# Placement of the sync engine's per-trip completion waits in the general edge and node passes, and the count that the vector engine awaits in the gated edge pass

A Trainium2 kernel in raw Bass, reviewed for correctness before it was run.

## The reference

~~~python
import numpy as np
import jax
import jax.numpy as jnp
def _softmax(x, axis=-1):
    return jax.nn.softmax(x, axis=axis)
def _gelu(x):
    return jax.nn.gelu(x, approximate=True)
def _silu(x):
    return jax.nn.silu(x)
def _sigmoid(x):
    return jax.nn.sigmoid(x)
def _layernorm(x, axis=-1, eps=1e-05):
    m = jnp.mean(x, axis=axis, keepdims=True)
    v = jnp.var(x, axis=axis, keepdims=True)
    return (x - m) / jnp.sqrt(v + eps)
def _scatter_add(tgt, idx, src, axis=0):
    return tgt.at[idx].add(src)
def _segment_sum(src, seg, n):
    return jax.ops.segment_sum(src, seg, n)
kernel_name = 'mk_gnn_preln_d4_gnn_r64_eba649'
def setup_inputs(seed: int=0):
    np.random.seed(seed)
    _w = jnp.asarray
    def _rec_inputs():
        import jax
        import jax.numpy as jnp
        _gk = jax.random.key(seed)
        x = -0.0003713 + 1 * jax.random.normal(jax.random.fold_in(_gk, 1), (100000, 128), jnp.float32)
        src = jax.random.randint(jax.random.fold_in(_gk, 2), (50000,), 0, 100000, jnp.int32)
        dst = jax.random.randint(jax.random.fold_in(_gk, 3), (50000,), 0, 100000, jnp.int32)
        _o = jnp.argsort(dst, stable=True)
        src = src[_o]
        dst = dst[_o]
        edge_weight = jax.random.uniform(jax.random.fold_in(_gk, 13), (50000,), jnp.float32, 0.0, 1)
        return (x, src, dst, edge_weight)
    x, src, dst, edge_weight = _rec_inputs()
    def _L0_gnn_setup():
        import jax, jax.numpy as jnp
        import numpy as np
        N_NODES = 100000
        IN_DIM = 128
        H_DIM = 128
        N_EDGES = 25000
        key = jax.random.key(seed)
        k1, k2, k3, k4, k5 = jax.random.split(key, 5)
        h = jax.random.normal(k1, (N_NODES, IN_DIM), dtype=jnp.float32)
        edge_src = jax.random.randint(k2, (N_EDGES,), 0, N_NODES, dtype=jnp.int64)
        edge_dst = jax.random.randint(k3, (N_EDGES,), 0, N_NODES, dtype=jnp.int64)
        bound = 1.0 / np.sqrt(IN_DIM)
        W = jax.random.uniform(k4, (H_DIM, IN_DIM), minval=-bound, maxval=bound, dtype=jnp.float32)
        b = jax.random.uniform(k5, (H_DIM,), minval=-bound, maxval=bound, dtype=jnp.float32)
        return {'h': h, 'edge_src': edge_src, 'edge_dst': edge_dst, 'W': W, 'b': b}
    _L0_gnn_all = _L0_gnn_setup()
    _L0_gnn_in = {k: v for k, v in _L0_gnn_all.items() if k in ('W', 'b')}
    del _L0_gnn_all
    def _L1_gnn_setup():
        import jax, jax.numpy as jnp
        import numpy as np
        N_NODES = 100000
        N_EDGES = 9375
        DIM = 128
        key = jax.random.key(seed)
        k = jax.random.split(key, 6)
        h = jax.random.normal(k[0], (N_NODES, DIM), dtype=jnp.float32)
        edge_index = jax.random.randint(k[1], (2, N_EDGES), 0, N_NODES, dtype=jnp.int64)
        s = 1.0 / np.sqrt(DIM)
        W_self = jax.random.normal(k[2], (DIM, DIM), dtype=jnp.float32) * s
        b_self = jax.random.normal(k[3], (DIM,), dtype=jnp.float32) * s
        W_nei = jax.random.normal(k[4], (DIM, DIM), dtype=jnp.float32) * s
        b_nei = jax.random.normal(k[5], (DIM,), dtype=jnp.float32) * s
        return {'h': h, 'edge_index': edge_index, 'W_self': W_self, 'b_self': b_self, 'W_nei': W_nei, 'b_nei': b_nei}
    _L1_gnn_all = _L1_gnn_setup()
    _L1_gnn_in = {k: v for k, v in _L1_gnn_all.items() if k in ('W_self', 'b_self', 'W_nei', 'b_nei')}
    del _L1_gnn_all
    def _L2_gnn_setup():
        import jax, jax.numpy as jnp
        import numpy as np
        N_NODES = 100000
        N_EDGES = 25000
        EMB = 128
        key = jax.random.key(seed)
        k1, k2, k3, k4, k5, k6 = jax.random.split(key, 6)
        embeddings = jax.random.normal(k1, (N_NODES, EMB), dtype=jnp.float32)
        edge_row = jax.random.randint(k2, (N_EDGES,), 0, N_NODES, dtype=jnp.int32)
        edge_col = jax.random.randint(k3, (N_EDGES,), 0, N_NODES, dtype=jnp.int32)
        edge_val = jax.random.uniform(k4, (N_EDGES,), dtype=jnp.float32)
        W1 = jax.random.normal(k5, (EMB, EMB), dtype=jnp.float32) * (1.0 / np.sqrt(EMB))
        W2 = jax.random.normal(k6, (EMB, EMB), dtype=jnp.float32) * (1.0 / np.sqrt(EMB))
        return {'embeddings': embeddings, 'edge_row': edge_row, 'edge_col': edge_col, 'edge_val': edge_val, 'W1': W1, 'W2': W2}
    _L2_gnn_all = _L2_gnn_setup()
    _L2_gnn_in = {k: v for k, v in _L2_gnn_all.items() if k in ('W1', 'W2')}
    del _L2_gnn_all
    def _L3_gnn_setup():
        import jax, jax.numpy as jnp
        import numpy as np
        N, E, D = (100000, 9375, 128)
        key = jax.random.key(seed)
        ks = jax.random.split(key, 6)
        s = 1.0 / np.sqrt(D)
        return {'h': jax.random.normal(ks[0], (N, D), dtype=jnp.float32), 'edge_index': jax.random.randint(ks[1], (2, E), 0, N, dtype=jnp.int64), 'Wg': jax.random.normal(ks[2], (2 * D, D), dtype=jnp.float32) * s, 'bg': jnp.zeros((D,), dtype=jnp.float32), 'Ws': jax.random.normal(ks[3], (D, D), dtype=jnp.float32) * s, 'bs': jnp.zeros((D,), dtype=jnp.float32), 'Wr': jax.random.normal(ks[4], (D, D), dtype=jnp.float32) * s, 'br': jnp.zeros((D,), dtype=jnp.float32)}
    _L3_gnn_all = _L3_gnn_setup()
    _L3_gnn_in = {k: v for k, v in _L3_gnn_all.items() if k in ('Wg', 'bg', 'Ws', 'bs', 'Wr', 'br')}
    del _L3_gnn_all
    return {'x': x, 'src': src, 'dst': dst, 'edge_weight': edge_weight, 'L0_gnn_W': _L0_gnn_in['W'], 'L0_gnn_b': _L0_gnn_in['b'], 'L1_gnn_W_self': _L1_gnn_in['W_self'], 'L1_gnn_b_self': _L1_gnn_in['b_self'], 'L1_gnn_W_nei': _L1_gnn_in['W_nei'], 'L1_gnn_b_nei': _L1_gnn_in['b_nei'], 'L2_gnn_W1': _L2_gnn_in['W1'], 'L2_gnn_W2': _L2_gnn_in['W2'], 'L3_gnn_Wg': _L3_gnn_in['Wg'], 'L3_gnn_bg': _L3_gnn_in['bg'], 'L3_gnn_Ws': _L3_gnn_in['Ws'], 'L3_gnn_bs': _L3_gnn_in['bs'], 'L3_gnn_Wr': _L3_gnn_in['Wr'], 'L3_gnn_br': _L3_gnn_in['br']}
def reference(x, src, dst, edge_weight, L0_gnn_W, L0_gnn_b, L1_gnn_W_self, L1_gnn_b_self, L1_gnn_W_nei, L1_gnn_b_nei, L2_gnn_W1, L2_gnn_W2, L3_gnn_Wg, L3_gnn_bg, L3_gnn_Ws, L3_gnn_bs, L3_gnn_Wr, L3_gnn_br):
    import jax
    import jax.numpy as jnp
    def _L0_gnn_ref(h, edge_src, edge_dst, W, b):
        import jax, jax.numpy as jnp
        import numpy as np
        N_NODES = 100000
        IN_DIM = 128
        H_DIM = 128
        N_EDGES = 25000
        agg = jax.ops.segment_sum(h[edge_src], edge_dst, num_segments=N_NODES)
        return agg @ W.T + b
    def _L1_gnn_ref(h, edge_index, W_self, b_self, W_nei, b_nei):
        import jax, jax.numpy as jnp
        import numpy as np
        N_NODES = 100000
        N_EDGES = 9375
        DIM = 128
        src, dst = (edge_index[0], edge_index[1])
        n = h.shape[0]
        msgs = h[src]
        agg = jax.ops.segment_sum(msgs, dst, num_segments=n)
        deg = jax.ops.segment_sum(jnp.ones_like(dst, dtype=h.dtype), dst, num_segments=n)
        deg = jnp.clip(deg, 1.0, None)[:, None]
        mean = agg / deg
        out = h @ W_self.T + b_self + mean @ W_nei.T + b_nei
        return jax.nn.relu(out)
    def _L2_gnn_ref(embeddings, edge_row, edge_col, edge_val, W1, W2):
        import jax, jax.numpy as jnp
        import numpy as np
        N_NODES = 100000
        N_EDGES = 25000
        EMB = 128
        gathered = embeddings[edge_col] * edge_val[:, None]
        relevant = jax.ops.segment_sum(gathered, edge_row, num_segments=N_NODES)
        non_interactive = relevant @ W1
        interactive = relevant * embeddings @ W2
        return non_interactive + interactive
    def _L3_gnn_ref(h, edge_index, Wg, bg, Ws, bs, Wr, br):
        import jax, jax.numpy as jnp
        import numpy as np
        N, E, D = (100000, 9375, 128)
        send, rec = (edge_index[0], edge_index[1])
        h_rec = h[rec]
        h_send = h[send]
        gate_in = h_rec @ Wg[:h.shape[1]] + h_send @ Wg[h.shape[1]:] + bg
        eta = jax.nn.sigmoid(gate_in)
        h_messages = eta * (h_send @ Ws + bs)
        h_agg = jax.ops.segment_sum(h_messages, rec, num_segments=h.shape[0])
        return h @ Wr + br + h_agg
    edge_index = jnp.stack([src, dst])
    h = jnp.maximum(_layernorm(x, axis=-1), 0.0)
    x = x + _L0_gnn_ref(h, src, dst, L0_gnn_W, L0_gnn_b)
    h = jnp.maximum(_layernorm(x, axis=-1), 0.0)
    x = x + _L1_gnn_ref(h, edge_index, L1_gnn_W_self, L1_gnn_b_self, L1_gnn_W_nei, L1_gnn_b_nei)
    h = jnp.maximum(_layernorm(x, axis=-1), 0.0)
    x = x + _L2_gnn_ref(h, src, dst, edge_weight, L2_gnn_W1, L2_gnn_W2)
    h = jnp.maximum(_layernorm(x, axis=-1), 0.0)
    x = x + _L3_gnn_ref(h, edge_index, L3_gnn_Wg, L3_gnn_bg, L3_gnn_Ws, L3_gnn_bs, L3_gnn_Wr, L3_gnn_br)
    return x
_drawn_inputs = setup_inputs
def setup_inputs(seed=0):
    import zlib
    import numpy as np
    out = dict(_drawn_inputs(seed))
    spreads = {'L3_gnn_bg': (0.0, 0.8), 'L3_gnn_bs': (0.0, 0.307), 'L3_gnn_br': (0.0, 0.1)}
    factors = {}
    for name, (base, spread) in spreads.items():
        noise = np.random.default_rng([zlib.crc32(name.encode()), seed]).standard_normal(out[name].shape)
        drawn = base * np.exp(spread * noise) if base else spread * noise
        out[name] = jnp.asarray(drawn.astype(out[name].dtype))
    for name, factor in factors.items():
        out[name] = (out[name] * factor).astype(out[name].dtype)
    return out
~~~

## The kernel before

This version passed the check below.

Parts that the change does not touch are left out, as marked.

~~~python
from contextlib import ExitStack
import numpy as np
import concourse.bass as bass
from concourse import mybir
F32 = mybir.dt.float32
BF16 = mybir.dt.bfloat16
I32 = mybir.dt.int32
ALU = mybir.AluOpType
ACT = mybir.ActivationFunctionType
AX = mybir.AxisListType
P = 128
NODES = 100000
EDGES = 50000
EPS = 1e-5
WIN = 160
NW = 4
BATCH = WIN * NW
NT = BATCH // P
BATCHES = -(-NODES // BATCH)
PADDED = BATCHES * BATCH
TAIL = NODES - (BATCHES - 1) * BATCH
CAP = 125
EROWS = EDGES // CAP
COLS = 400
HALO = CAP
SPAN = COLS + 2 * HALO
WINDOWS = 640
GROUPS = WINDOWS // P
HI = WINDOWS // 32
SLOTS = 4
ROW = P + 3
INV, NMEAN, NMI = P, P + 1, P + 2
PARAMS = 20
SRC, DST, LOC, DEG, EWT = 0, 4, 8, 12, 16
TILES = EDGES // CAP
TRASH = PADDED
SUM = P + 1
NOWHERE = -4096.0
def settle(eng, moved):
    eng.sem_inc(moved, 1)
class Batch:
    def __init__(self, i, c):
# ... lines 43 to 52 left out
    def real(self):
        return not isinstance(self.n, int) or 0 <= self.n < BATCHES
class Event:
    def __init__(self, sem, layers, moved):
        self.sem, self.layers, self.moved = sem, layers, moved
    def wait(self, eng, layer, b):
        if not b.before:
            base = BATCHES * sum(l < layer for l in self.layers)
            eng.wait_ge(self.sem, base + b.n + 1)
            if eng.engine == mybir.EngineType.SP and not isinstance(b.n, int):
                settle(eng, self.moved)
class Landed:
    def __init__(self, sems, per, moved):
        self.sems, self.per, self.moved = sems, per, moved
    def wait(self, eng, layer, b):
        if not b.before:
            laps = len(range(b.slot, BATCHES, SLOTS))
            base = sum(v for l, v in self.per.items() if l < layer) * laps
            eng.wait_ge(self.sems[b.slot], base + self.per[layer] * (b.lap + 1))
            if eng.engine == mybir.EngineType.SP and not isinstance(b.n, int):
                settle(eng, self.moved)
    def all(self, eng, layer):
        for s in range(SLOTS):
            last = Batch(0, range(s, BATCHES, SLOTS)[-1])
            last.slot, last.lap = s, last.n // SLOTS
            self.wait(eng, layer, last)
def steps(eng, depth, body):
    first = -(-depth // SLOTS) + 1
    last = (BATCHES - 1) // SLOTS
    for i in range(first):
        for u in range(SLOTS):
            body(Batch(i, u))
    with eng.Fori(first, last) as i:
        for u in range(SLOTS):
            body(Batch(i, u))
    for t in range(last * SLOTS, BATCHES + depth):
        body(Batch(t // SLOTS, t % SLOTS))
def build(nc, x, src, dst, edge_weight, W0, b0, W_self, b_self, W_nei, b_nei, W1, W2,
# ... lines 91 to 93 left out
    with ctx:
        def sem(name):
            return ctx.enter_context(nc.semaphore(name))
        def sb(name, shape, dt=F32, of=ctx):
            return of.enter_context(nc.sbuf_tensor(name, shape, dt))
        def dram(name, shape, dt=F32):
            return nc.dram_tensor(name, shape, dt, kind="Internal").ap()
# ... lines 101 to 106 left out
        iota_pair = sb("iota_pair", [P, NW, 2 * P])
        params = sb("params", [P, BATCHES + 3, PARAMS], I32)
        flag = sb("flag", [1, 1], I32)
        g_earlier = sb("g_earlier", [CAP, CAP])
# ... lines 111 to 214 left out
        ps_e = ctx.enter_context(nc.psum_tensor("ps_e", [P, 1024], F32))
        ps_t = ctx.enter_context(nc.psum_tensor("ps_t", [P, 1024], F32))
        ps_o = ctx.enter_context(nc.psum_tensor("ps_o", [P, 2, 1024], F32))
        joined = sem("joined")
        moved = sem("moved")
        ALL = (0, 1, 3)
        def ev(name, layers=ALL):
            return Event(sem(name), [l for l in layers if l in ALL], moved)
        def landed(name, per):
            return Landed([sem(f"{name}{s}") for s in range(SLOTS)], {l: v for l, v in per.items() if l in ALL}, moved)
        ep_in = landed("ep_in", {l: 16 for l in ALL})
        gathered = landed("gathered", {0: 64, 1: 64, 2: 64, 3: 128})
# ... lines 227 to 260 left out
        g_zeroed = sem("g_zeroed")
        g_added = sem("g_added")
        g_diagd = sem("g_diagd")
        g_keys = sem("g_keys")
# ... lines 265 to 269 left out
        g_gate = sem("g_gate")
        g_eta = sem("g_eta")
        g_msgd = sem("g_msgd")
        g_comb = sem("g_comb")
# ... lines 274 to 276 left out
        gn_sums_in = sem("gn_sums_in")
        gn_stored = sem("gn_stored")
        gn_var = sem("gn_var")
        gn_std = sem("gn_std")
# ... lines 281 to 407 left out
        def dve_prepare(dve):
# ... lines 409 to 503 left out
            to = params[:].bitcast(F32)
            wins = BATCHES * NW
            def column(tab, at):
                return tab[0:CAP, 0:BATCHES, at:at + NW]
            def windows(ap):
                return ap[0:CAP, 0:wins].rearrange("p (n k) -> p n k", k=NW)
# ... lines 510 to 530 left out
        def sp_layer(sp, l):
            store = {0: 6, 1: 5, 2: 5, 3: 4}[l]
            width = P if l == 0 else ROW
            def body(t):
                b = t
                if b.real:
# ... lines 537 to 543 left out
                    if l:
                        n_norm.wait(sp, l, b.back(SLOTS))
                    if l == 0 and b.n is not None and isinstance(b.n, int) and b.n == BATCHES - 1:
                        sp.dma_start(xn[:, b.slot, 0, 0:P], x[NODES - TAIL:NODES - TAIL + P, :]
                                     ).then_inc(x_in.sems[b.slot], 16)
# ... lines 549 to 552 left out
                b = t.back(store)
                if not b.real:
                    return
                if l < 3:
                    n_fin.wait(sp, l, b)
                    sp.dma_start(node_rows(l + 1, b), xo[:, b.slot]).then_inc(x_stored.sems[b.slot], 16)
                else:
                    n_out.wait(sp, l, b)
                    if isinstance(b.n, int) and b.n == BATCHES - 1:
                        sp.dma_start(out[NODES - TAIL:NODES - TAIL + P, :], xo[:, b.slot, 0, 0:P]
                                     ).then_inc(x_stored.sems[b.slot], 16)
# ... lines 564 to 571 left out
        def pool_layer(pool, l):
            width = P if l == 0 else ROW
            def body(b):
# ... lines 575 to 578 left out
                if l == 3:
                    e_normd.wait(pool, l, b.back(SLOTS))
                settle(pool, moved)
                for k in range(2 * NW if l == 3 else NW):
                    nc.gpsimd.indirect_dma_start(
# ... lines 584 to 587 left out
        def new_row_stats(dve, l, b, mid):
            s = b.slot
            n_mm.wait(dve, l, b)
            x_in.wait(dve, l, b)
            if l == 0 and isinstance(b.n, int) and b.n == BATCHES - 1:
                dve.wait_ge(x_tail, 16)
            x_stored.wait(dve, l, b.back(SLOTS))
            if l == 0 or l == 2:
                nc.vector.tensor_tensor(xo[:, s, :, 0:P], update(l, b), xn[:, s, :, 0:P], ALU.add
                                        ).then_inc(n_out.sem, 1)
# ... lines 598 to 608 left out
            n_std.wait(dve, l, b.back(SLOTS))
            settle(dve, moved)
            for r in range(NT):
                last = nc.vector.bn_aggr(var[:, s, r, :], stat[:, s, r, :])
# ... lines 613 to 626 left out
        def dve_layer(dve, l):
            v = nc.vector
            def body0(t):
# ... lines 630 to 647 left out
                def mid(k):
                    if not e.real:
                        return
                    s = e.slot
# ... lines 652 to 656 left out
                    if k == 1:
                        e_stats.wait(dve, l, e)
                        e_nmi.wait(dve, l, e.back(SLOTS))
                        e_std.wait(dve, l, e.back(SLOTS))
                        settle(dve, moved)
                        for w in range(NW):
                            last = v.bn_aggr(evar[:, s, w, :], estat[:, s, w, :])
# ... lines 664 to 670 left out
            def body12(t):
# ... lines 672 to 683 left out
                def mid(k):
                    if k or not e.real:
                        return
                    s = e.slot
# ... lines 688 to 797 left out
                if b.real:
                    e_gate.wait(act, l, b)
                    e_msg.wait(act, l, b.back(2))
                    a.activation(eta[:, b.c % 2], ps_o[:, 1, :].rearrange("p (w c) -> p w c", w=NW)[:, :, 0:P],
                                 ACT.Sigmoid).then_inc(e_eta.sem, 1)
                b = t.back(2)
                if b.real:
                    s = b.slot
                    gathered.wait(act, l, b)
                    e_tr.wait(act, l, b.back(SLOTS))
                    for w in range(NW, 2 * NW):
                        last = a.activation(eh[:, s, w, :], rows[:, s, w, 0:P], ACT.Identity,
                                            bias=rows[:, s, w, NMI:NMI + 1], scale=rows[:, s, w, INV:INV + 1])
                    last.then_inc(e_normd.sem, 1)
                    normalise_nodes(b)
                    e_tr.wait(act, l, b)
                    e_gate.wait(act, l, b.back(2))
                    a.activation(eh_t[:, b.c % 2], ps_e[:].rearrange("p (w c) -> p w c", c=P), ACT.Relu
                                 ).then_inc(e_ht.sem, 1)
                    take_nodes(b)
            steps(act, (5, 4, 4, 3)[l], (body0, body12, body12, body3)[l])
        def pe_layer(pe, l):
            def aggregate(b):
                s = b.slot
                e_norm.wait(pe, l, b)
                e_sel.wait(pe, l, b)
                n_aggt.wait(pe, l, b.back(1))
                for w in range(NW):
                    mm = pe.matmul(ps_e[:, 2 * P * w:2 * P * w + WIN], msg[:, s, w, :],
                                   sel[:, s, WIN * w:WIN * (w + 1)], start=True, stop=True)
                mm.then_inc(e_agg.sem, 1)
            def turn_nodes(b):
                n_norm.wait(pe, l, b)
                (n_prod if l == 2 else n_ht).wait(pe, l, b.back(1))
                for r in range(NT):
                    mm = pe.transpose(ps_t[:, P * r:P * (r + 1)], xh[:, b.slot, r, :], ident[:])
                mm.then_inc(n_tr.sem, 1)
            def start_with(b, bias):
                o = 0 if l == 3 else b.c % 2
                pe.matmul(ps_o[:, o, 0:4 * P], ones3[:], bias[:].rearrange("p q f -> p (q f)"),
                          start=True, stop=False, skip_group_check=True)
                pe.matmul(ps_o[:, o, 4 * P:BATCH], ones3[:], bias[:, 0, :],
                          start=True, stop=False, skip_group_check=True)
            def body012(t):
                b = t.back(3 if l == 0 else 2)
                if b.real:
                    aggregate(b)
                    if l:
                        turn_nodes(b)
                b = t.back(4 if l == 0 else 3)
                if not b.real:
                    return
                s = b.slot
                n_aggt.wait(pe, l, b)
                if l == 1:
                    n_ht.wait(pe, l, b)
                if l == 2:
                    n_prod.wait(pe, l, b)
                n_out.wait(pe, l, b.back(2))
                if l < 2:
                    start_with(b, (bias0, bias1)[l])
                terms = {0: [(agg_t, w0t)], 1: [(h_t, wselft), (agg_t, wneit)], 2: [(agg_t, w1), (prod_t, w2)]}[l]
                for r in range(NT):
                    for k, (left, w) in enumerate(terms):
                        mm = pe.matmul(ps_o[:, b.c % 2, P * r:P * (r + 1)], left[:, s, P * r:P * (r + 1)], w[:],
                                       start=(l == 2 and k == 0), stop=(k == len(terms) - 1),
                                       skip_group_check=True)
                mm.then_inc(n_mm.sem, 1)
            def body3(t):
                e = t.back(2)
                if e.real:
                    s = e.slot
                    e_norm.wait(pe, l, e)
                    e_normd.wait(pe, l, e)
                    e_ht.wait(pe, l, e.back(1))
                    for w in range(2 * NW):
                        mm = pe.transpose(ps_e[:, P * w:P * (w + 1)], eh[:, s, w, :], ident[:])
                    mm.then_inc(e_tr.sem, 1)
                b = t.back(3)
                if b.real:
                    s = b.slot
                    n_out.wait(pe, l, b.back(1))
                    n_ht.wait(pe, l, b)
                    start_with(b, bias3)
                    for r in range(NT):
                        pe.matmul(ps_o[:, 0, P * r:P * (r + 1)], h_t[:, s, P * r:P * (r + 1)], wr[:],
                                  start=False, stop=False, skip_group_check=True)
                    e_sel.wait(pe, l, b)
                    e_msg.wait(pe, l, b)
                    for w in range(NW):
                        for k in range(2):
                            mm = pe.matmul(ps_o[:, 0, P * (w + k):P * (w + k + 1)],
                                           sel[:, s, P * (2 * w + k):P * (2 * w + k + 1)], msg[:, s, w, :],
                                           start=False, stop=(k == 0 or w == NW - 1), skip_group_check=True)
                    mm.then_inc(n_mm.sem, 1)
                if e.real:
                    turn_nodes(e)
                    e_ht.wait(pe, l, e)
                    e_msg.wait(pe, l, e.back(1))
                    for w in range(0, NW, 2):
                        pe.matmul(ps_o[:, 1, 2 * P * w:2 * P * (w + 2)], ones3[:],
                                  biase[:].rearrange("p q f -> p (q f)"), start=True, stop=False,
                                  skip_group_check=True)
                    for w in range(NW):
                        pe.matmul(ps_o[:, 1, 2 * P * w:2 * P * (w + 1)], eh_t[:, e.c % 2, w, :], wg_ws[:],
                                  start=False, stop=False, skip_group_check=True)
                        mm = pe.matmul(ps_o[:, 1, 2 * P * w:2 * P * w + P], eh_t[:, e.c % 2, NW + w, :], wg_rec[:],
                                       start=False, stop=True, skip_group_check=True)
                    mm.then_inc(e_gate.sem, 1)
            steps(pe, (4, 3, 3, 3)[l], body3 if l == 3 else body012)
        key_of = {0: 1, 1: 1, 2: 0, 3: 1}
        fetch = {0: (0,), 1: (0,), 2: (1,), 3: (0, 1)}
        def fetches(l, k):
            return 16 * TILES * sum(len(fetch[m]) for m in range(l - k, l)), 16 * len(fetch[l])
        class Steps:
            def __init__(self, eng, sem, base, per):
                self.eng, self.sem, self.base, self.per = eng, sem, base, per
            def turn(self, t):
                self.at, self.n = self.base + self.per * t, 0
            def __call__(self, ins):
                self.n += 1
                assert self.n <= self.per
                ins.then_inc(self.sem, 1)
                self.eng.wait_ge(self.sem, self.at + self.n)
        EDGE_STEPS = 13
        NODE_STEPS = 11
        def general_zero(eng, k):
            with eng.Fori(0, BATCHES) as t:
                eng.dma_start(sums[bass.ds(BATCH * t, BATCH), :].rearrange("(r p) c -> p r c", p=P),
                              g_zero[:].rearrange("p (r c) -> p r c", c=SUM)).then_inc(g_zeroed, 16)
            eng.dma_start(sums[TRASH:TRASH + P, :], g_zero[:, 0:SUM]).then_inc(g_zeroed, 16)
            eng.wait_ge(g_zeroed, 16 * (BATCHES + 1) * (k + 1))
        def sp_edges(sp, l, k):
            general_zero(sp, k)
            with sp.Fori(0, TILES) as t:
                sp.wait_ge(g_added, 16 * TILES * k + 16 * t)
                settle(sp, moved)
                sp.dma_start(g_edge[:], edges[:, bass.ds(t, 1), :].rearrange("p a c -> p (a c)")
                             ).then_inc(g_edge_in, 16)
        def pool_edges(pool, l, k):
            fetched, own = fetches(l, k)
            pool.wait_ge(g_zeroed, 16 * (BATCHES + 1) * (k + 1))
            with pool.Fori(0, TILES) as t:
                pool.wait_ge(g_edge_in, 16 * TILES * k + 16 * t + 16)
                settle(pool, moved)
                for j, f in enumerate(fetch[l]):
                    nc.gpsimd.indirect_dma_start(
                        rows[0:CAP, 0, j, 0:P], None, nodes[l],
                        bass.IndirectOffsetOnAxis(ap=g_edge[:, f:f + 1], axis=0)).then_inc(g_rows_in, 16)
                pool.wait_ge(g_totald, TILES * k + t + 1)
                settle(pool, moved)
                nc.gpsimd.indirect_dma_start(
                    sums, bass.IndirectOffsetOnAxis(ap=g_to[:, 0:1], axis=0), g_total[:], None,
                    compute_op=ALU.add).then_inc(g_added, 16)
            pool.wait_ge(g_added, 16 * TILES * (k + 1))
        def dve_edges(dve, l, k):
            v = nc.vector
            then = Steps(dve, g_step, TILES * EDGE_STEPS * k, EDGE_STEPS)
            fetched, own = fetches(l, k)
            with dve.Fori(0, TILES) as t:
                then.turn(t)
                n = TILES * k + t + 1
                dve.wait_ge(g_edge_in, 16 * TILES * k + 16 * t + 16)
                then(v.tensor_copy(g_key[:], g_edge[:, key_of[l]:key_of[l] + 1]))
                v.tensor_scalar(g_diag[:], ident[0:CAP, 0:CAP], g_key[:], None, ALU.mult).then_inc(g_diagd, 1)
                dve.wait_ge(g_keys, n)
                then(v.tensor_scalar(g_same[:], ps_e[0:CAP, 0:CAP], g_key[:], None, ALU.is_equal))
                then(v.tensor_tensor(g_before[:], g_same[:], g_earlier[:], ALU.mult))
                then(v.tensor_reduce(g_prior[:], g_before[:], AX.X, ALU.max))
                then(v.tensor_tensor(g_tof[:], g_trash[:], g_key[:], ALU.subtract))
                then(v.scalar_tensor_tensor(out=g_tof[:], in0=g_tof[:], scalar=g_prior[:], in1=g_key[:],
                                            op0=ALU.mult, op1=ALU.add))
                then(v.tensor_copy(g_to[:], g_tof[:]))
                m = len(fetch[l])
                dve.wait_ge(g_rows_in, fetched + own * t + own)
                for j in range(m):
                    last = v.bn_stats(estat[0:CAP, 0, j, :], rows[0:CAP, 0, j, 0:P])
                then(last)
                settle(dve, moved)
                for j in range(m):
                    last = v.bn_aggr(evar[0:CAP, 0, j, :], estat[0:CAP, 0, j, :])
                last.then_inc(g_var, 1)
                dve.wait_ge(g_std, n)
                then(v.reciprocal(einv[0:CAP, 0, 0:m], estd[0:CAP, 0, 0:m]))
                then(v.scalar_tensor_tensor(out=enmi[0:CAP, 0, 0:m], in0=evar[0:CAP, 0, 0:m, 0], scalar=-1.0,
                                            in1=einv[0:CAP, 0, 0:m], op0=ALU.mult, op1=ALU.mult))
                for j in range(m):
                    last = v.tensor_scalar(eh[0:CAP, 0, j, :], rows[0:CAP, 0, j, 0:P], einv[0:CAP, 0, j:j + 1],
                                           enmi[0:CAP, 0, j:j + 1], ALU.mult, ALU.add)
                if l == 3:
                    last.then_inc(g_hd, 1)
                    dve.wait_ge(g_eta, n)
                    v.tensor_tensor(g_msg[:, 0:P], ps_o[0:CAP, 1, P:2 * P], eta[0:CAP, 0, 0, :], ALU.mult
                                    ).then_inc(g_msgd, 1)
                else:
                    then(last)
                    w = g_edge[:, 2:3].bitcast(F32) if l == 2 else 1.0
                    v.tensor_scalar(g_msg[:, 0:P], eh[0:CAP, 0, 0, :], 0.0, w, ALU.max, ALU.mult
                                    ).then_inc(g_msgd, 1)
                dve.wait_ge(g_comb, n)
                v.tensor_copy(g_total[:], ps_e[0:CAP, 512:512 + SUM]).then_inc(g_totald, 1)
                while then.n < EDGE_STEPS:
                    then(v.memset(g_before[0:1, 0:1], 0.0))
        def act_edges(act, l, k):
            a = nc.scalar
            with act.Fori(0, TILES) as t:
                n = TILES * k + t + 1
                m = len(fetch[l])
                act.wait_ge(g_var, n)
                a.activation(estd[0:CAP, 0, 0:m], evar[0:CAP, 0, 0:m, 1], ACT.Sqrt, bias=eps_col[0:CAP, :]
                             ).then_inc(g_std, 1)
                if l == 3:
                    act.wait_ge(g_tr, t + 1)
                    a.activation(eh_t[:, 0, 0:2, 0:CAP], ps_t[:, 0:2 * P].rearrange("p (w c) -> p w c", c=P)[:, :, 0:CAP],
                                 ACT.Relu).then_inc(g_ht, 1)
                    act.wait_ge(g_gate, t + 1)
                    a.activation(eta[0:CAP, 0, 0, :], ps_o[0:CAP, 1, 0:P], ACT.Sigmoid).then_inc(g_eta, 1)
        def pe_edges(pe, l, k):
            with pe.Fori(0, TILES) as t:
                n = TILES * k + t + 1
                pe.wait_ge(g_diagd, n)
                pe.matmul(ps_e[0:CAP, 0:CAP], g_ones[:], g_diag[:], start=True, stop=True).then_inc(g_keys, 1)
                if l == 3:
                    pe.wait_ge(g_hd, t + 1)
                    for j in range(2):
                        mm = pe.transpose(ps_t[:, P * j:P * j + CAP], eh[0:CAP, 0, j, :], ident[0:CAP, 0:CAP])
                    mm.then_inc(g_tr, 1)
                    pe.wait_ge(g_ht, t + 1)
                    pe.matmul(ps_o[0:CAP, 1, 0:2 * P], ones3[:, 0:CAP], biase[:, 0:2, :].rearrange("p q f -> p (q f)"),
                              start=True, stop=False, skip_group_check=True)
                    pe.matmul(ps_o[0:CAP, 1, 0:2 * P], eh_t[:, 0, 0, 0:CAP], wg_ws[:],
                              start=False, stop=False, skip_group_check=True)
                    pe.matmul(ps_o[0:CAP, 1, 0:P], eh_t[:, 0, 1, 0:CAP], wg_rec[:],
                              start=False, stop=True, skip_group_check=True).then_inc(g_gate, 1)
                pe.wait_ge(g_msgd, n)
                pe.matmul(ps_e[0:CAP, 512:512 + SUM], g_same[:], g_msg[:], start=True, stop=True).then_inc(g_comb, 1)
        def per_batch(eng, body):
            with eng.Fori(0, BATCHES - 1) as t:
                body(t)
            body(BATCHES - 1)
        def sp_nodes(sp, l, k):
            def body(t):
                n = BATCHES * k + t
                last = isinstance(t, int)
                at = Batch(0, 0)
                at.n = t
                if not last or n:
                    sp.wait_ge(gn_stored, 16 * n)
                    settle(sp, moved)
                if l == 0 and last:
                    sp.dma_start(xn[:, 0, 0, 0:P], x[NODES - TAIL:NODES - TAIL + P, :]).then_inc(gn_in, 16)
                    sp.wait_ge(gn_in, 16 * n + 16)
                    sp.dma_start(xn[0:TAIL - P, 0, 1, 0:P], x[NODES - TAIL + P:NODES, :]).then_inc(x_tail, 16)
                else:
                    sp.dma_start(xn[:, 0, :, 0:P], node_rows(l, at)[:, :, 0:P]).then_inc(gn_in, 16)
                sp.dma_start(g_sums[:], sums[bass.ds(BATCH * t, BATCH), :].rearrange("(r p) c -> p r c", p=P)
                             ).then_inc(gn_sums_in, 16)
                sp.wait_ge(gn_out, n + 1)
                settle(sp, moved)
                if l < 3:
                    sp.dma_start(node_rows(l + 1, at), xo[:, 0]).then_inc(gn_stored, 16)
                elif last:
                    sp.dma_start(out[NODES - TAIL:NODES - TAIL + P, :], xo[:, 0, 0, 0:P]).then_inc(gn_stored, 16)
                    sp.dma_start(out[NODES - TAIL + P:NODES, :], xo[0:TAIL - P, 0, 1, 0:P]).then_inc(out_tail, 16)
                    sp.wait_ge(out_tail, 16)
                else:
                    sp.dma_start(out[bass.ds(BATCH * t, BATCH), :].rearrange("(r p) c -> p r c", p=P),
                                 xo[:, 0, :, 0:P]).then_inc(gn_stored, 16)
            per_batch(sp, body)
            sp.wait_ge(gn_stored, 16 * BATCHES * (k + 1))
        def dve_nodes(dve, l, k):
            v = nc.vector
            then = Steps(dve, gn_step, BATCHES * NODE_STEPS * k, NODE_STEPS)
            stats_of = {0: xn, 1: xo}
            def body(t):
                then.turn(t)
                n = BATCHES * k + t + 1
                dve.wait_ge(gn_in, 16 * n)
                if l == 0 and isinstance(t, int):
                    dve.wait_ge(x_tail, 16)
                for again, x_rows in enumerate((xn, xo)):
                    for r in range(NT):
                        last = v.bn_stats(stat[:, 0, r, :], x_rows[:, 0, r, 0:P])
                    then(last)
                    settle(dve, moved)
                    for r in range(NT):
                        last = v.bn_aggr(var[:, 0, r, :], stat[:, 0, r, :])
                    last.then_inc(gn_var, 1)
                    dve.wait_ge(gn_std, 2 * n - 1 + again)
                    then(v.reciprocal(x_rows[:, 0, :, INV], std[:, 0, :]))
                    then(v.tensor_scalar(x_rows[:, 0, :, NMEAN], var[:, 0, :, 0], -1.0, None, ALU.mult))
                    last = v.tensor_tensor(x_rows[:, 0, :, NMI], x_rows[:, 0, :, NMEAN], x_rows[:, 0, :, INV], ALU.mult)
                    if again:
                        last.then_inc(gn_out, 1)
                        break
                    then(last)
                    for r in range(NT):
                        last = v.tensor_scalar(xh[:, 0, r, :], xn[:, 0, r, 0:P], xn[:, 0, r, INV:INV + 1],
                                               xn[:, 0, r, NMI:NMI + 1], ALU.mult, ALU.add)
                    dve.wait_ge(gn_sums_in, 16 * n)
                    if l == 1:
                        then(v.tensor_scalar(g_deg[:], g_sums[:, :, P], 1.0, None, ALU.max))
                        then(v.reciprocal(g_deg[:], g_deg[:]))
                        for r in range(NT):
                            last = v.tensor_scalar(g_mean[:, r, :], g_sums[:, r, 0:P], g_deg[:, r:r + 1], None, ALU.mult)
                    else:
                        last = v.tensor_copy(g_mean[:], g_sums[:, :, 0:P])
                    last.then_inc(gn_ready, 1)
                    if l == 2:
                        dve.wait_ge(gn_take, n)
                        v.tensor_tensor(prod_t[:, 0, :], agg_t[:, 0, :], h_t[:, 0, :], ALU.mult).then_inc(gn_prod, 1)
                    dve.wait_ge(gn_mm, n)
                    add_to = xn[:, 0, :, 0:P]
                    if l == 3:
                        then(v.tensor_tensor(g_mean[:], g_mean[:], xn[:, 0, :, 0:P], ALU.add))
                        add_to = g_mean[:]
                    new = ps_o[:, 0, 0:BATCH].rearrange("p (r f) -> p r f", f=P)
                    if l == 1:
                        then(v.scalar_tensor_tensor(out=xo[:, 0, :, 0:P], in0=new, scalar=0.0, in1=add_to,
                                                    op0=ALU.max, op1=ALU.add))
                    else:
                        then(v.tensor_tensor(xo[:, 0, :, 0:P], new, add_to, ALU.add))
                while then.n < NODE_STEPS:
                    then(v.memset(g_deg[0:1, 0:1], 0.0))
            per_batch(dve, body)
        def act_nodes(act, l, k):
            a = nc.scalar
            def body(t):
                n = BATCHES * k + t + 1
                act.wait_ge(gn_var, 2 * n - 1)
                a.activation(std[:, 0, :], var[:, 0, :, 1], ACT.Sqrt, bias=eps_col[:]).then_inc(gn_std, 1)
                act.wait_ge(gn_tr, n)
                a.copy(agg_t[:, 0, :], ps_e[:, 0:BATCH])
                a.activation(h_t[:, 0, :], ps_t[:, 0:BATCH], ACT.Relu).then_inc(gn_take, 1)
                act.wait_ge(gn_var, 2 * n)
                a.activation(std[:, 0, :], var[:, 0, :, 1], ACT.Sqrt, bias=eps_col[:]).then_inc(gn_std, 1)
            per_batch(act, body)
        def pe_nodes(pe, l, k):
            def body(t):
                n = BATCHES * k + t + 1
                pe.wait_ge(gn_ready, n)
                for r in range(NT):
                    pe.transpose(ps_e[:, P * r:P * (r + 1)], g_mean[:, r, :], ident[:])
                for r in range(NT):
                    mm = pe.transpose(ps_t[:, P * r:P * (r + 1)], xh[:, 0, r, :], ident[:])
                mm.then_inc(gn_tr, 1)
                pe.wait_ge(gn_take, n)
                bias = (bias0, bias1, None, bias3)[l]
                if l == 2:
                    pe.wait_ge(gn_prod, t + 1)
                else:
                    pe.matmul(ps_o[:, 0, 0:4 * P], ones3[:], bias[:].rearrange("p q f -> p (q f)"),
                              start=True, stop=False, skip_group_check=True)
                    pe.matmul(ps_o[:, 0, 4 * P:BATCH], ones3[:], bias[:, 0, :],
                              start=True, stop=False, skip_group_check=True)
                terms = {0: [(agg_t, w0t)], 1: [(h_t, wselft), (agg_t, wneit)], 2: [(agg_t, w1), (prod_t, w2)],
                         3: [(h_t, wr)]}[l]
                for r in range(NT):
                    for j, (left, w) in enumerate(terms):
                        mm = pe.matmul(ps_o[:, 0, P * r:P * (r + 1)], left[:, 0, P * r:P * (r + 1)], w[:],
                                       start=(l == 2 and j == 0), stop=(j == len(terms) - 1), skip_group_check=True)
                mm.then_inc(gn_mm, 1)
            per_batch(pe, body)
        block = ctx.enter_context(nc.Block())
        def program(eng, prepare, layer, edges_pass, nodes_pass):
            prepare(eng)
            join(eng, 1)
            general = eng.value_load(flag[0:1, 0:1], min_val=0, max_val=1)
            with eng.If(general > 0):
                for l in range(4):
                    edges_pass(eng, l, l)
                    join(eng, 2 + 2 * l)
                    nodes_pass(eng, l, l)
                    join(eng, 3 + 2 * l)
            with eng.Else():
                k = 1
                for l in range(4):
                    if l == 2:
                        edges_pass(eng, l, 0)
                        k += 1
                        join(eng, k)
                        nodes_pass(eng, l, 0)
                    else:
                        layer(eng, l)
                    k += 1
                    join(eng, k)
        def nothing(eng, l, k):
            pass
        @block.sync
        def _(sp):
            program(sp, sp_prepare, sp_layer, sp_edges, sp_nodes)
        @block.gpsimd
        def _(pool):
            program(pool, pool_prepare, pool_layer, pool_edges, nothing)
        @block.scalar
        def _(act):
            program(act, act_prepare, act_layer, act_edges, act_nodes)
        @block.tensor
        def _(pe):
            program(pe, pe_prepare, pe_layer, pe_edges, pe_nodes)
        @block.vector
        def _(dve):
            program(dve, dve_prepare, dve_layer, dve_edges, dve_nodes)
_INS = ["x", "src", "dst", "edge_weight", "L0_gnn_W", "L0_gnn_b", "L1_gnn_W_self", "L1_gnn_b_self",
        "L1_gnn_W_nei", "L1_gnn_b_nei", "L2_gnn_W1", "L2_gnn_W2", "L3_gnn_Wg", "L3_gnn_bg", "L3_gnn_Ws",
        "L3_gnn_bs", "L3_gnn_Wr", "L3_gnn_br"]
def kernel(**inputs):
# ... lines 1205 to 1208 left out
    for name in _INS:
        a = np.ascontiguousarray(inputs[name])
        arrays[f"in_{name}"] = a
        args.append(nc.dram_tensor(f"in_{name}", a.shape, mybir.dt.from_np(a.dtype), kind="ExternalInput").ap())
    args.append(nc.dram_tensor("out_x", (NODES, P), F32, kind="ExternalOutput").ap())
# ... lines 1214 to 1217 left out
~~~

## The change

The general passes handle one edge tile or one node batch at a time, and the sync engine must not refill a buffer until the previous trip has drained. The change makes each trip end by waiting for its own result: `g_added` for an edge tile, `gn_stored` for a node batch. The special case on the first trip and the separate closing wait then go away. The vector engine's wait for the sigmoid now counts from the start of the layer 3 pass, because only that layer increments `g_eta`.

~~~diff
--- before.py
+++ after.py
@@ -929,12 +929,12 @@
             eng.wait_ge(g_zeroed, 16 * (BATCHES + 1) * (k + 1))
         def sp_edges(sp, l, k):
             general_zero(sp, k)
             with sp.Fori(0, TILES) as t:
-                sp.wait_ge(g_added, 16 * TILES * k + 16 * t)
-                settle(sp, moved)
                 sp.dma_start(g_edge[:], edges[:, bass.ds(t, 1), :].rearrange("p a c -> p (a c)")
                              ).then_inc(g_edge_in, 16)
+                sp.wait_ge(g_added, 16 * TILES * k + 16 * t + 16)
+                settle(sp, moved)
         def pool_edges(pool, l, k):
             fetched, own = fetches(l, k)
             pool.wait_ge(g_zeroed, 16 * (BATCHES + 1) * (k + 1))
             with pool.Fori(0, TILES) as t:
@@ -985,9 +985,9 @@
                     last = v.tensor_scalar(eh[0:CAP, 0, j, :], rows[0:CAP, 0, j, 0:P], einv[0:CAP, 0, j:j + 1],
                                            enmi[0:CAP, 0, j:j + 1], ALU.mult, ALU.add)
                 if l == 3:
                     last.then_inc(g_hd, 1)
-                    dve.wait_ge(g_eta, n)
+                    dve.wait_ge(g_eta, t + 1)
                     v.tensor_tensor(g_msg[:, 0:P], ps_o[0:CAP, 1, P:2 * P], eta[0:CAP, 0, 0, :], ALU.mult
                                     ).then_inc(g_msgd, 1)
                 else:
                     then(last)
@@ -1040,11 +1040,8 @@
                 n = BATCHES * k + t
                 last = isinstance(t, int)
                 at = Batch(0, 0)
                 at.n = t
-                if not last or n:
-                    sp.wait_ge(gn_stored, 16 * n)
-                    settle(sp, moved)
                 if l == 0 and last:
                     sp.dma_start(xn[:, 0, 0, 0:P], x[NODES - TAIL:NODES - TAIL + P, :]).then_inc(gn_in, 16)
                     sp.wait_ge(gn_in, 16 * n + 16)
                     sp.dma_start(xn[0:TAIL - P, 0, 1, 0:P], x[NODES - TAIL + P:NODES, :]).then_inc(x_tail, 16)
@@ -1062,10 +1059,11 @@
                     sp.wait_ge(out_tail, 16)
                 else:
                     sp.dma_start(out[bass.ds(BATCH * t, BATCH), :].rearrange("(r p) c -> p r c", p=P),
                                  xo[:, 0, :, 0:P]).then_inc(gn_stored, 16)
+                sp.wait_ge(gn_stored, 16 * n + 16)
+                settle(sp, moved)
             per_batch(sp, body)
-            sp.wait_ge(gn_stored, 16 * BATCHES * (k + 1))
         def dve_nodes(dve, l, k):
             v = nc.vector
             then = Steps(dve, gn_step, BATCHES * NODE_STEPS * k, NODE_STEPS)
             stats_of = {0: xn, 1: xo}
~~~

## The check

The check is the build for the chip, then a run in the instruction-level simulator with its race detector on. The run must end, and the outputs must be finite and agree with the reference within bounds. The ways it can end:

A. it passes
B. a data race: two accesses to the same memory (SBUF, PSUM or DRAM) that nothing orders, a PSUM bank conflict among them
C. a semaphore race: a wait that different increments can meet, or an increment or clear that is not ordered with a wait and can change what the wait sees
D. deadlock or hang: instructions wait on each other for ever, whether the build finds the cycle, the simulator stops, or the run times out
E. NaN or inf turns up in an output or on the way
F. wrong values: finite, but they differ from the reference by more than the check allows
G. a read of memory that was never written or still holds another tile's data, or an access out of bounds
H. the build refuses the kernel: no space, an operand or instruction that the hardware rules do not allow, or a check of the builder such as low-precision accumulation
I. the chip stops the program with an error

## The review, before the run

**What runs.** The old code waited for `g_eta` to reach `TILES * k + t + 1`. In the `If` branch layer 3 has k = 3, so that is at least 1201, while `g_eta` rises only under `if l == 3`, at most to 400. That branch would have hung, yet the old version passed, so the check's inputs take `Else`. There only layer 2 uses the edited passes, with k = 0. The `If` branch still has to build.

**g_added against SP.** TILES = 50000 / 125 = 400.
- The old trip t waited for 16t and then loaded `g_edge`. The new trip t loads, then waits for 16t + 16.
- The load of trip t+1 therefore still follows the add of trip t, at the same value.
- Trip 0 waited for 0 before, which orders nothing when k = 0. For k > 0 the last wait of the pass before, 16·400·k, covers it.
- The last trip now waits for 6400. Pool's add supplies that and needs only `g_totald`, so there is no cycle.

**g_edge reuse.** The readers are DVE (`g_key`, the weight column) and Pool's gather offsets.
- DVE waits for `g_rows_in` before it raises `g_totald`, and Pool waits for `g_totald` before the add.
- So `g_added` at 16t + 16 covers both readers before the next load.

**gn_stored against SP.** BATCHES = 157.
- The loop runs t = 0 to 155 and one static call has t = 156.
- Each call makes one 16-count store on every branch, the `elif last` arm included.
- The wait for `16 * n + 16` sits at body level, after the `if/elif/else`, so every arm reaches it.
- At t = 156 with k = 0 it is 2512 = 16·157, exactly the deleted closing wait.

**xn, g_sums and xo.**
- The next loads into `xn` and `g_sums` follow `sp.wait_ge(gn_out, n + 1)`, which DVE raises after its last use.
- DVE overwrites `xo` in trip t+1 only after `gn_in` at 16(t+2). SP issues that load after the store wait of trip t. This order is unchanged.

**First node trip, the least trusted place.** The old trip 0 had a wait and a `settle` between the join and the dynamic DMAs; the new one has neither.
- The `gn_stored` wait was for 0, so only the `settle` could matter.
- The code puts `settle` on SP after register-valued waits (`not isinstance(b.n, int)`). The calls to `join` pass Python integers.
- Even without the join, SP now leaves the edge loop having waited for `g_added` = 6400 and settled.
- That add follows `g_totald`, which follows `g_std` from ACT and `g_comb` from PE. Earlier users of `xn` slot 0 and every add into `sums` are therefore behind it.
- The load from `sums` has a more direct order than before, since SP itself has seen the last add.

**First edge trip.** `general_zero` ends on a constant wait. `g_edge` has no earlier user in `Else`, and `edges` dates from the prepare phase, behind the first join.

**Semaphore races.** One add at a time is in flight on `g_added`, because the next needs a `g_edge_in` that SP issues only after seeing the last. One store at a time is in flight on `gn_stored`. No wait can be met by a different increment. `moved` is never awaited in the code shown, and its count is the same: 400 in the edge pass and 157 in the node pass.

**g_eta.** `t + 1` matches `g_ht`, `g_tr` and `g_gate`, which use the same form. Layer 3 runs the general edge pass once, so the count starts from zero. Fast layer 3 signals `e_eta`, a different semaphore.

**Handover to layer 3.** SP waits for the last store into `nodes[3]` before the join, so Pool's gathers see finished rows.

**Build.** Expressions such as `16 * TILES * k + 16 * t + 16` are already used in `pool_edges`. `n` was already multiplied by 16 on SP. One register-valued wait replaces another in each loop, so register demand hardly moves.

**Shapes, dtypes, numerics, PSUM.** No operand, bank or arithmetic changes, so values and finiteness stand as in the passing version.

Chances: A 93%, B 2%, C 1.5%, D 1.5%, E 0.3%, F 0.5%, G 0.4%, H 0.6%, I 0.2%.

Forecast: A.

## The result

The version passed the check.

## Which parts matter

Each of these was run through the same check:

- the change without its part at lines 933 to 937 (from `sp.wait_ge(g_added, 16 * TILES * k + 16 * t)`) of the kernel before: passed the check
- the change without its part at lines 989 to 989 (from `dve.wait_ge(g_eta, n)`) of the kernel before: passed the check
- the change without its part at lines 1066 to 1067 (from `per_batch(sp, body)`) of the kernel before: passed the check

## Why

**Which branch ran.** The version without the `g_eta` part still holds `dve.wait_ge(g_eta, n)` with `n = TILES * k + t + 1`, and it passed. In the `If` branch layer 3 has k = 3, so its first wait is for 1201. The shown code raises `g_eta` only under `if l == 3` in `act_edges`, at most 400 times. A run through that branch would have stopped there, so the check took `Else`. There layer 2 alone uses the edited passes, with k = 0. The corrected `dve.wait_ge(g_eta, t + 1)` is right by count, but it was not run.

**Edge tiles.** The old trip t waited for 16t and then loaded `g_edge`; the new one loads and then waits for `16 * TILES * k + 16 * t + 16`. The load of trip t+1 follows the same value in both. Both forms passed.
- The add behind that value waits for `g_totald`, which DVE raises after its last read of `g_edge` and after `g_rows_in`. So both readers are done before the next load.
- A closing wait for 16t would let the next load overwrite a tile still being read (not run).
- The +16 value placed above the load would deadlock (not run). In SP's code the wait would stand before the load. The load would supply `g_edge_in`, which DVE and Pool need before the add in `pool_edges`, and that add alone raises `g_added`. SP would wait for Pool's add, and Pool for SP's load.

**Node batches.** BATCHES is 157, and every arm of the store's `if`/`elif`/`else` raises `gn_stored` by 16 once. The new wait stands after the arms, so the last trip, t = 156, waits for 16·156 + 16 = 2512. That equals the deleted `sp.wait_ge(gn_stored, 16 * BATCHES * (k + 1))`. It stands before the join, so layer 3 gathers only landed rows. A wait for `16 * n` there would stop at 2496 and leave the last store open at the join (not run).

**What the third run adds.** That run restores only lines 1066 to 1067. Read as printed, the deletion at the top of the body stays, so no trip waits for its store and only the closing wait for 2512 remains. It passed. By the order in the code the per-trip wait is enough to protect `xo`, but this run shows that the check does not need it.

One possible reason is queue order. SP issues the load of trip t+1 after the store of trip t, and DVE waits for that load in `gn_in` before it overwrites `xo`. The Trainium skill's "DMA: Bandwidth & Descriptors" says that within one queue of one DMA engine, a later descriptor's completion means that the earlier one has finished reading, though not writing. Reading is all that the reuse of `xo` needs, but the statement holds engine by engine, so the load would have to run on every engine that the store used. No run tests this order alone.

The third run also lacks one `settle(sp, moved)` per node trip and still ends, so nothing on the path taken needs those increments of `moved`.

**Not settled.** The `If` branch was built but not run. Every line of the edited passes that depends on k > 0 or on l other than 2 rests on counting alone. No run shows the deletion at lines 1044 to 1046 left out alone.

## On a chip

The pass leaves the `If` branch untried, with its corrected `g_eta` count; this rests on the code and on the run without that part. On the path taken, the shipped version waits for the full multiple of 16 before each reuse of `g_edge` and `xo` and before the join, which the Trainium skill's DMA page names as the sign that data has landed. That page also warns that an accumulating scatter loses additions when one DMA repeats a destination row, and whether the trash rows behind `g_to` keep the indices distinct depends on a set-up of `g_trash` that is not shown.

## The review in hindsight

The forecast was right. The deciding step was "That branch would have hung, yet the old version passed, so the check's inputs take `Else`". It cut the question down to layer 2 with k = 0, and the run without the `g_eta` part confirms it. The match of 2512 to the deleted closing wait then closed the handover to layer 3.

One point needs a note and one was loose. The `xo` argument rests, soundly, on "SP issues that load after the store wait of trip t". That holds in this version, but the run that drops the per-trip wait passed too, so it is a sufficient order and not the only one that could be at work.

The count of `moved` as "157 in the node pass" covers only the moved call. `sp_nodes` has a second `settle(sp, moved)` after `sp.wait_ge(gn_out, n + 1)`, so SP adds 314 in that pass, before and after the change. The conclusion that the count is unchanged stands.

## What to carry to other kernels

When a wait moves from the top of a loop trip to its end, compare with the old ones the value that stands before each reuse and the value that stands at the loop's exit. Then check the first trip, which loses its wait, and every arm of a branch, which must reach the new one. Before crediting a corrected count, work out from the counts whether the check enters that branch at all: here the uncorrected count passed too. A wait that is enough for safety may still not be what the check needs, and a pass without it does not show that a chip can do without it.
